# A change to a kernel

A Trainium2 kernel in Tile for eight cores. Each change is traced through the code before it is run; then its result is given, and at the end why.

## The inputs

From the reference program:

~~~python
kernel_name = 'mk_flamingo_gated_d1_seqx_r4_1289a8'
~~~

The reference program's inputs, by name, type and shape, before any split over the cores:

~~~text
x: bfloat16 [32, 128, 256]
ctx_1024: bfloat16 [32, 128, 256]
g_xattn: bfloat16 [1]
g_ffn: bfloat16 [1]
L0_xattn_w: bfloat16 [1, 1, 256]
L0_xattn_u: bfloat16 [1, 1, 256]
L0_ffn_clip_x: bfloat16 [1]
L0_ffn_clip_down: bfloat16 [1]
L0_ffn_w_gate: bfloat16 [704, 256]
L0_ffn_w_up: bfloat16 [704, 256]
L0_ffn_w_down: bfloat16 [256, 704]
~~~

## The kernel

This version passes the check below.

~~~python
from concourse import mybir
import concourse.bass as bass
from concourse.replica_groups import CoreAddress, get_dma_mask_from_physical, logical_to_physical_core_id
MESH = ("core_a", "core_b", "hbm")
F32 = mybir.dt.float32
BF = mybir.dt.bfloat16
F16 = mybir.dt.float16
ALU = mybir.AluOpType
AF = mybir.ActivationFunctionType
AX = mybir.AxisListType
POOL = mybir.EngineType.Pool
G = [list(range(8))]
MAGIC = 1536.0
EPS = 1e-5
def input_shard_spec():
    return {
        "x": (MESH, None, None),
        "ctx_1024": (None, None, MESH),
        "L0_xattn_w": (None, None, MESH),
        "L0_xattn_u": (None, None, MESH),
        "L0_ffn_w_gate": (MESH, None),
        "L0_ffn_w_up": (MESH, None),
        "L0_ffn_w_down": (MESH, None),
    }
def peers(arm):
    base = arm.logical - arm.logical % 8
    me = arm.logical % 8
    for d in (4, 5, 6, 7, 1, 2, 3):
        q = ((me // 4 if d < 4 else 1 - me // 4) * 4) + (me + d) % 4
        phys = logical_to_physical_core_id(base + q, arm.node_id_4)
        yield q, CoreAddress.from_physical(phys), get_dma_mask_from_physical(arm.pa.phys, phys)
def kernel(tc, ins, outs):
    nc = tc.nc
    V, S, P, T = nc.vector, nc.scalar, nc.gpsimd, nc.tensor
    x, ctx = ins["x"], ins["ctx_1024"]
    out = outs[0]
    from contextlib import ExitStack
    E = mybir.EngineType
    with ExitStack() as es:
        es.enter_context(tc.manual_schedule(engines={E.DVE, E.Activation, E.PE, E.SP, E.Pool}))
        sb = es.enter_context(tc.sbuf_pool(name="sb", bufs=1))
        big = es.enter_context(tc.psum_pool(name="big", bufs=4))
        ptr = es.enter_context(tc.psum_pool(name="ptr", bufs=2))
        psm = es.enter_context(tc.psum_pool(name="psm", bufs=2))
        def t(shape, dt, name):
            return sb.tile(shape, dt, name=name)
        S.preload_act_table_set("natural_log_exp_and_others")
        dif = t([128, 128], F32, "dif")
        P.iota(dif[:], pattern=[[1, 128]], base=0, channel_multiplier=-1, allow_small_or_imprecise_dtypes=True)
        wv = t([128, 32], BF, "wv")
        uv = t([128, 32], BF, "uv")
        ctxt = t([128, 32, 32], BF, "ctxt")
        xt = t([128, 4, 256], BF, "xt")
        par = t([128, 4], BF, "par")
        wgu = t([88, 2, 256], BF, "wgu")
        wd = t([32, 704], BF, "wd")
        nc.sync.dma_start(out=wv[:], in_=ins["L0_xattn_w"][:, :, :].rearrange("a b c -> (a b) c").to_broadcast([128, 32]))
        for q in range(2):
            nc.sync.dma_start(out=ctxt[:, 16 * q:16 * q + 16], in_=ctx[16 * q:16 * q + 16].rearrange("b t c -> t b c"))
        nc.sync.dma_start(out=uv[:], in_=ins["L0_xattn_u"][:, :, :].rearrange("a b c -> (a b) c").to_broadcast([128, 32]))
        nc.sync.dma_start(out=wgu[:, 0], in_=ins["L0_ffn_w_gate"][:, :])
        nc.sync.dma_start(out=wgu[:, 1], in_=ins["L0_ffn_w_up"][:, :])
        nc.sync.dma_start(out=xt[:], in_=x[:, :, :].rearrange("b t c -> t b c"))
        for i, n in enumerate(("g_xattn", "g_ffn", "L0_ffn_clip_x", "L0_ffn_clip_down")):
            nc.sync.dma_start(out=par[:, i:i + 1], in_=ins[n][:].unsqueeze(0).to_broadcast([128, 1]))
        nc.sync.dma_start(out=wd[:], in_=ins["L0_ffn_w_down"][:, :])
        pid = nc.sync.partition_id()
        wkv = t([128, 4, 32, 8], BF, "wkv")
        rcv = t([128, 4, 8, 4, 8], BF, "rcv")
        gmine = t([128, 2, 2, 88], BF, "gmine")
        gall = t([128, 2, 2, 8, 88], BF, "gall")
        dmine = t([128, 6, 32], BF, "dmine")
        dall = t([128, 8, 6, 32], BF, "dall")
        fin = t([128, 8, 4, 256], BF, "fin")
        a2a = tc.collective(replica_groups=G, shared_outs=[rcv[:]], sems=2)
        cc = a2a.__enter__()
        Dm = t([128, 128], F32, "Dm")
        idf = t([128, 128], F32, "idf")
        idb = t([128, 128], BF, "idb")
        idh = t([128, 128], F16, "idh")
        ones = t([1, 128], F32, "ones")
        nhalf = t([128, 4], F32, "nhalf")
        epst = t([128, 1], F32, "epst")
        lnh = t([128, 1], F32, "lnh")
        mag = t([128, 1], F32, "mag")
        junk = t([128, 512], BF, "junk")
        h = t([128, 6, 512], BF, "h")
        V.memset(junk[:].bitcast(F32), 0.0)
        V.memset(ones[:], 1.0)
        V.memset(nhalf[:], -0.5)
        V.memset(epst[:], EPS)
        V.memset(mag[:], MAGIC)
        V.memset(dmine[64:128, 5], 0.0)
        V.memset(h[64:128, 5], 0.0)
        V.scalar_tensor_tensor(Dm[:], dif[:], -1.0, dif[:], ALU.mult, ALU.max)
        V.tensor_scalar(Dm[:], Dm[:], -1.0, 0.0, ALU.add, ALU.max)
        def warm(n):
            d = big.tile([128, 512], F32, name="bank")
            for i in range(n):
                T.matmul(d[:], junk[:, 0:128], junk[:], start=True, stop=True, skip_group_check=True)
        arg = t([128, 32, 128], F32, "arg")
        K = t([128, 32, 128], BF, "K")
        X = t([128, 2, 32, 32], BF, "X")
        X2 = t([128, 2, 32, 32], BF, "X2")
        eu = t([128, 32], F32, "eu")
        eum = t([128, 32], BF, "eum")
        def mkarg(eng, a, b):
            eng.tensor_tensor(out=arg[:, a:b], in0=Dm[:].unsqueeze(1).to_broadcast([128, b - a, 128]),
                              in1=wv[:, a:b].unsqueeze(2).to_broadcast([128, b - a, 128]), op=ALU.mult)
        def mkK(a, b):
            S.activation(K[:, a:b], arg[:, a:b], AF.Exp)
        warm(15)
        mkarg(P, 20, 26)
        mkarg(P, 26, 32)
        mkarg(V, 0, 2)
        mkK(0, 2)
        mkarg(V, 2, 8)
        mkK(2, 8)
        mkarg(V, 8, 14)
        for q in range(2):
            S.activation(X[:, 0, 16 * q:16 * q + 16], ctxt[:, 16 * q:16 * q + 16], AF.Exp)
        S.activation(eu[:], uv[:], AF.Exp)
        V.tensor_scalar(idf[:], dif[:], 0.0, None, ALU.is_equal)
        V.tensor_copy(idb[:], idf[:])
        mkarg(V, 14, 20)
        mkK(8, 14)
        mkK(14, 20)
        for q in range(2):
            V.tensor_tensor(out=X[:, 1, 16 * q:16 * q + 16], in0=X[:, 0, 16 * q:16 * q + 16], in1=ctxt[:, 16 * q:16 * q + 16], op=ALU.mult)
        V.tensor_scalar(eum[:], eu[:], -1.0, None, ALU.add)
        for j in range(2):
            V.tensor_tensor(out=X2[:, j], in0=X[:, j], in1=eum[:].unsqueeze(1).to_broadcast([128, 32, 32]), op=ALU.mult)
        mkK(20, 26)
        mkK(26, 32)
        pe = t([128, 4], F32, "pe")
        S.activation(pe[:, 0:2], par[:, 0:2], AF.Exp, scale=2.0)
        S.activation(pe[:, 2:4], par[:, 2:4], AF.Exp, scale=-1.0)
        banks = {}
        def kmm(g):
            ps = big.tile([128, 8, 2, 32], F32, name="bank")
            for c in range(8):
                T.matmul(ps[:, c], K[:, 8 * g + c], X[:, :, :, 8 * g + c], start=c == 0, stop=False, skip_group_check=True)
            banks[g] = (ps, t([128, 8, 32], F32, f"lnd{g}"))
        def imm(g):
            T.matmul(banks[g][0][:].rearrange("p c j b -> p (c j) b"), idb[:], X2[:, :, :, 8 * g:8 * g + 8].rearrange("p j b c -> p c j b"), start=False, stop=True, skip_group_check=True)
        def ln(g):
            S.activation(banks[g][1][:], banks[g][0][:, :, 0], AF.Ln)
        def ex(g):
            S.activation(banks[g][1][:], banks[g][1][:], AF.Exp, scale=-1.0)
        def mul(g):
            ps, lnd = banks[g]
            V.scalar_tensor_tensor(wkv[:, g].rearrange("p b c -> p c b"), ps[:, :, 1], tg[:, 0:1], lnd[:], ALU.mult, ALU.mult)
        kmm(0), kmm(1), imm(0), imm(1), kmm(2), imm(2), kmm(3), imm(3)
        wmx = t([88, 2], F32, "wmx")
        wiv = t([88, 2], F32, "wiv")
        wq = t([88, 2, 256], F16, "wq")
        wqb = t([88, 2, 256], BF, "wqb")
        dmx = t([32, 1], F32, "dmx")
        div = t([32, 1], F32, "div")
        dsc = t([32, 1], F32, "dsc")
        dq = t([32, 704], F16, "dq")
        dqb = t([32, 704], BF, "dqb")
        st = t([128, 4, 6], F32, "st")
        mv = t([128, 4, 2], F32, "mv")
        rs = t([128, 4], F32, "rs")
        mrs = t([128, 4], F32, "mrs")
        tg = t([128, 2], F32, "tg")
        sc = t([128, 2], F32, "sc")
        V.tensor_reduce(wmx[:], wgu[:], AX.X, ALU.max, apply_absolute_value=True)
        V.tensor_copy(idh[:], idf[:])
        V.tensor_scalar(wmx[:], wmx[:], 1.0 / 127.0, None, ALU.mult)
        V.bn_stats(st[:, 0], xt[:, 0])
        V.reciprocal(wiv[:], wmx[:])
        V.bn_stats(st[:, 1], xt[:, 1])
        V.tensor_scalar(pe[:], pe[:], 1.0, None, ALU.add)
        V.bn_stats(st[:, 2], xt[:, 2])
        V.reciprocal(pe[:], pe[:])
        V.bn_stats(st[:, 3], xt[:, 3])
        V.tensor_scalar(tg[:], pe[:, 0:2], -2.0, 1.0, ALU.mult, ALU.add)
        V.tensor_scalar(sc[:], pe[:, 2:4], 1.0 / 127.0, None, ALU.mult)
        ln(0), ln(1), ex(0), ex(1), ln(2), ln(3), ex(2), ex(3)
        mul(0)
        for b in range(4):
            V.bn_aggr(mv[:, b], st[:, b])
        mul(1)
        S.activation(rs[:], mv[:, :, 1], AF.Ln, bias=epst[:])
        S.activation(rs[:], rs[:], AF.Exp, scale=-0.5)
        S.preload_act_table_set("sigmoid_and_others")
        mul(2)
        mul(3)
        V.scalar_tensor_tensor(mrs[:], mv[:, :, 0], -1.0, rs[:], ALU.mult, ALU.mult)
        for j in range(2):
            P.tensor_scalar(wq[:, j], wgu[:, j], wiv[:, j:j + 1], MAGIC, ALU.mult, ALU.add)
        for j in range(2):
            P.tensor_scalar(wqb[:, j], wq[:, j], -MAGIC, wmx[:, j:j + 1], ALU.add, ALU.mult)
        pt = ptr.tile([128, 544], BF, name="tr")
        for ht in range(2):
            for j in range(2):
                o = (ht * 2 + j) * 88
                T.transpose(pt[:, o:o + 88], wqb[:, j, 128 * ht:128 * ht + 128], idb[:88, :88])
        S.activation(gmine[:].rearrange("p a b c -> p (a b c)"), pt[:, 0:352], AF.Copy)
        V.tensor_reduce(dmx[:], wd[:], AX.X, ALU.max, apply_absolute_value=True)
        V.tensor_scalar(dmx[:], dmx[:], 1.0 / 127.0, None, ALU.mult)
        V.reciprocal(div[:], dmx[:])
        V.tensor_tensor(out=dsc[:], in0=dmx[:], in1=tg[:32, 1:2], op=ALU.mult)
        r1, l1 = cc.sems
        for arm in tc.SwitchCoreId([POOL], n=128):
            me = arm.logical % 8
            tot = 0
            for g in range(4):
                for q, tgt, mask in peers(arm):
                    cc.remote_dma(rcv[:, g, me], wkv[:, g, 4 * q:4 * q + 4], remote_sem=r1, local_sem=l1, pid=tgt.pnc, routing_id=tgt.rid, dma_engine_mask=mask)
                    tot += bin(mask).count("1")
            P.tensor_copy(rcv[:, :, me].rearrange("p g b c -> p g (b c)"), wkv[:, :, 4 * me:4 * me + 4].rearrange("p g b c -> p g (b c)"))
            cc.wait_inc(r1, tot, acquire=[rcv[:]])
            cc.wait_inc(l1, tot, acquire_for_writing=[wkv[:]])
        a2a.__exit__(None, None, None)
        wgt = tc.collective(replica_groups=G, shared_outs=[gall[:], dall[:]], sems=3, stream="w")
        cc = wgt.__enter__()
        r2, r3, l2 = cc.sems
        for arm in tc.SwitchCoreId([POOL], n=128):
            me = arm.logical % 8
            for q, tgt, mask in peers(arm):
                for ht in range(2):
                    for j in range(2):
                        cc.remote_dma(gall[:, ht, j, me], gmine[:, ht, j], remote_sem=r2, local_sem=l2, pid=tgt.pnc, routing_id=tgt.rid, dma_engine_mask=mask)
            P.tensor_copy(gall[:, :, :, me].rearrange("p a b c -> p (a b) c"), gmine[:].rearrange("p a b c -> p (a b) c"))
        P.tensor_scalar(dq[:], wd[:], div[:], MAGIC, ALU.mult, ALU.add)
        P.tensor_scalar(dqb[:], dq[:], -MAGIC, dsc[:], ALU.add, ALU.mult)
        for k in range(6):
            n = 128 if k < 5 else 64
            T.transpose(pt[:n, 352 + 32 * k:352 + 32 * k + 32], dqb[:, 128 * k:128 * k + n], idb[:32, :32])
        sgt = t([128, 4, 256], BF, "sgt")
        for b in range(4):
            S.activation(sgt[:, b].rearrange("p (g r c) -> p r g c", g=4, r=8), xt[:, b].rearrange("p (r g c) -> p r g c", r=8, g=4), AF.Sigmoid, scale=rs[:, b:b + 1], bias=mrs[:, b:b + 1])
        S.activation(dmine[:, 0:5].rearrange("p a b -> p (a b)"), pt[:, 352:512], AF.Copy)
        S.activation(dmine[:64, 5], pt[:64, 512:544], AF.Copy)
        x1 = t([128, 4, 256], BF, "x1")
        yy = t([128, 4, 256], BF, "yy")
        st2 = t([128, 4, 6], F32, "st2")
        mv2 = t([128, 4, 2], F32, "mv2")
        rs2 = t([128, 4], F32, "rs2")
        xn = t([128, 4, 256], F16, "xn")
        xd = t([128, 4, 256], F32, "xd")
        m1 = t([128, 4], F32, "m1")
        m1s = t([128, 4], F32, "m1s")
        m1r = t([128, 1], F32, "m1r")
        nm = t([128, 2], F32, "nm")
        nmr = t([128, 4], F32, "nmr")
        pT = [ptr.tile([128, 512], F16, name="tr") for _ in range(2)]
        def f1(b):
            V.tensor_tensor(out=yy[:, b].rearrange("p (q c) -> p q c", c=8), in0=sgt[:, b].rearrange("p (q c) -> p q c", c=8), in1=rcv[:, :, :, b].rearrange("p g r c -> p (g r) c"), op=ALU.mult)
        def split(ap):
            return ap.rearrange("p (r g c) -> p r g c", r=8, g=4)
        def f2(b):
            V.tensor_tensor(out=split(x1[:, b]), in0=split(xt[:, b]), in1=yy[:, b].rearrange("p (g r c) -> p r g c", g=4, r=8), op=ALU.add)
        def f3(b):
            V.bn_stats(st2[:, b], x1[:, b])
        def f4(b):
            V.bn_aggr(mv2[:, b], st2[:, b])
        def rstd(a):
            P.tensor_scalar(rs2[:, a:a + 2], mv2[:, a:a + 2, 1], EPS, None, ALU.add)
            P.tensor_tensor(out=rs2[:, a:a + 2], in0=rs2[:, a:a + 2], in1=nhalf[:, a:a + 2], op=ALU.pow)
        f1(0), f1(1), f2(0), f2(1), f3(0), f3(1), f4(0), f1(2), f4(1)
        V.tensor_scalar(nm[:], mv2[:, 0:2, 0], -1.0, None, ALU.mult)
        for b in range(2):
            S.activation(xd[:, b], x1[:, b], AF.Identity, bias=nm[:, b:b + 1])
        rstd(0)
        f1(3), f2(2), f2(3), f3(2), f3(3), f4(2), f4(3)
        V.tensor_scalar(xd[:, 2], x1[:, 2], mv2[:, 2, 0:1], None, ALU.subtract)
        V.tensor_scalar(xd[:, 3], x1[:, 3], mv2[:, 3, 0:1], None, ALU.subtract)
        for arm in tc.SwitchCoreId([POOL], n=128):
            me = arm.logical % 8
            tot = 0
            for q, tgt, mask in peers(arm):
                cc.remote_dma(dall[:, me], dmine[:], remote_sem=r3, local_sem=l2, pid=tgt.pnc, routing_id=tgt.rid, dma_engine_mask=mask)
                tot += bin(mask).count("1")
            P.tensor_copy(dall[:, me], dmine[:])
            cc.wait_inc(r2, 4 * tot, acquire=[gall[:]])
            cc.wait_inc(r3, tot, acquire=[dall[:]])
            cc.wait_inc(l2, 5 * tot, acquire_for_writing=[gmine[:], dmine[:]])
        wgt.__exit__(None, None, None)
        s1 = [t([1, 1], F32, f"s1{i}") for i in range(2)]
        s8 = [t([1, 8], F32, f"s8{i}") for i in range(2)]
        ids = [t([128, 128], F32, f"ids{i}") for i in range(2)]
        mx = tc.collective(replica_groups=G, shared_outs=[s8[0][:]], sems=1)
        cc = mx.__enter__()
        rstd(2)
        for i in range(2):
            P.tensor_tensor(out=ids[i][:], in0=idf[:], in1=sc[:, i:i + 1].to_broadcast([128, 128]), op=ALU.mult)
        V.tensor_reduce(m1[:], xd[:], AX.X, ALU.max, apply_absolute_value=True)
        V.tensor_tensor(out=m1s[:], in0=m1[:], in1=rs2[:], op=ALU.mult)
        V.tensor_reduce(m1r[:], m1s[:], AX.X, ALU.max)
        V.scalar_tensor_tensor(nmr[:], mv2[:, :, 0], -1.0, rs2[:], ALU.mult, ALU.mult)
        for b in range(4):
            S.activation(xn[:, b], x1[:, b], AF.Identity, scale=rs2[:, b:b + 1], bias=nmr[:, b:b + 1])
        S.preload_act_table_set("silu_and_others")
        def allmax(cc, m, i):
            pq = psm.tile([1, 128], F32, name="sm")
            T.matmul(pq[:], m[:], ids[i][:], start=True, stop=True)
            V.tensor_reduce(s1[i][:], pq[:], AX.X, ALU.max)
            (r,) = cc.sems
            inc = cc.remote_dma_broadcast_einops(s8[i][:], s1[i][:], remote_sem=r, repeat="R p f -> S p (R f)")
            cc.wait_inc(r, inc, acquire=[s8[i][:]])
        def allmax2(i):
            pb = psm.tile([128, 8], F32, name="sm")
            T.matmul(pb[:], ones[:], s8[i][:], start=True, stop=True)
            mm = t([128, 1], F32, f"mm{i}")
            iv = t([128, 1], F32, f"iv{i}")
            V.tensor_reduce(mm[:], pb[:], AX.X, ALU.max)
            V.reciprocal(iv[:], mm[:])
            return mm, iv
        warm(4)
        allmax(cc, m1r, 0)
        for b in range(4):
            for ht in range(2):
                T.transpose(pT[ht][:, 128 * b:128 * b + 128], xn[:, b, 128 * ht:128 * ht + 128], idh[:])
            warm(1)
        mx.__exit__(None, None, None)
        mx = tc.collective(replica_groups=G, shared_outs=[s8[1][:]], sems=1)
        cc = mx.__enter__()
        sx, ix = allmax2(0)
        warm(3)
        xq = t([128, 2, 512], F16, "xq")
        xqT = t([128, 2, 512], BF, "xqT")
        V.tensor_scalar(xq[:, 0], pT[0][:], ix[:], MAGIC, ALU.mult, ALU.add)
        S.activation(xq[:, 1], pT[1][:], AF.Identity, scale=ix[:], bias=mag[:])
        for ht in range(2):
            V.tensor_scalar(xq[:, ht], xq[:, ht], MAGIC + 127.0, MAGIC - 128.0, ALU.min, ALU.max)
            V.tensor_scalar(xqT[:, ht], xq[:, ht], -MAGIC, None, ALU.add)
        m2k = t([128, 3], F32, "m2k")
        ha = t([128, 4, 512], BF, "ha")
        gv = gall[:].rearrange("p a b r c -> p a b (r c)")
        for k in range(6):
            M = 128 if k < 5 else 64
            pgu = []
            for j in range(2):
                pg = big.tile([128, 512], F32, name="bank")
                for ht in range(2):
                    T.matmul(pg[:M], gv[:, ht, j, 128 * k:128 * k + M], xqT[:, ht], start=ht == 0, stop=ht == 1)
                pgu.append(pg)
            sgk = t([128, 512], F32, f"sgk{k}")
            S.activation(sgk[:M], pgu[0][:M], AF.Silu, scale=sx[:M])
            V.scalar_tensor_tensor(h[:M, k], pgu[1][:M], sx[:M], sgk[:M], ALU.mult, ALU.mult)
            if 0 < k < 5:
                S.activation(ha[:, k - 1], h[:, k - 1], AF.Abs)
            if 1 < k < 5:
                P.tensor_tensor(out=ha[:, k - 1].bitcast(mybir.dt.int16), in0=ha[:, k - 2].bitcast(mybir.dt.int16), in1=ha[:, k - 1].bitcast(mybir.dt.int16), op=ALU.max)
        V.tensor_reduce(m2k[:, 0:1], h[:, 4], AX.X, ALU.max, apply_absolute_value=True)
        V.tensor_reduce(m2k[:, 1:2], ha[:, 3], AX.X, ALU.max)
        V.tensor_reduce(m2k[:, 2:3], h[:, 5], AX.X, ALU.max, apply_absolute_value=True)
        m2 = t([128, 1], F32, "m2")
        V.tensor_reduce(m2[:], m2k[:], AX.X, ALU.max)
        allmax(cc, m2, 1)
        mx.__exit__(None, None, None)
        warm(5)
        fc = tc.collective(replica_groups=G, shared_outs=[fin[:, 1:]], sems=9)
        cc = fc.__enter__()
        sh, ih = allmax2(1)
        warm(3)
        hq = t([128, 6, 512], F16, "hq")
        hb = t([128, 6, 512], BF, "hb")
        hs = [slice(128 * b, 128 * b + 128) for b in range(4)]
        V.tensor_scalar(hq[:, :, hs[0]], h[:, :, hs[0]], ih[:], MAGIC, ALU.mult, ALU.add)
        for b in range(1, 4):
            S.activation(hq[:, :, hs[b]], h[:, :, hs[b]], AF.Identity, scale=ih[:], bias=mag[:])
        def quant(b):
            V.tensor_scalar(hq[:, :, hs[b]], hq[:, :, hs[b]], MAGIC + 127.0, MAGIC - 128.0, ALU.min, ALU.max)
            V.tensor_scalar(hb[:, :, hs[b]], hq[:, :, hs[b]], -MAGIC, None, ALU.add)
        quant(0)
        for b in range(4):
            po = big.tile([128, 256], F32, name="bank")
            for k in range(6):
                n = 128 if k < 5 else 64
                T.matmul(po[:].rearrange("p (r c) -> p r c", r=8), hb[:n, k, hs[b]], dall[:n, :, k], start=k == 0, stop=k == 5)
            if b < 3:
                quant(b + 1)
            V.scalar_tensor_tensor(fin[:, 0, b], po[:], sh[:], x1[:, b], ALU.mult, ALU.add)
        near, far, l5 = cc.sems[:4], cc.sems[4:8], cc.sems[8]
        for arm in tc.SwitchCoreId([POOL], n=128):
            me = arm.logical % 8
            n = {q: bin(mask).count("1") for q, tgt, mask in peers(arm)}
            if me == 0:
                cc.wait_entry_barrier(synchronizes=[fin[:, 1:]])
                for b in range(4):
                    cc.wait_inc(near[b], n[1] + n[2] + n[3], acquire=[fin[:, 1:4, b]])
                    cc.wait_inc(far[b], n[4] + n[5] + n[6] + n[7], acquire=[fin[:, 4:8, b]])
            else:
                for b in range(4):
                    for q, tgt, mask in peers(arm):
                        if q == 0:
                            cc.remote_dma(fin[:, me, b], fin[:, 0, b], remote_sem=(near if me < 4 else far)[b], local_sem=l5, pid=tgt.pnc, routing_id=tgt.rid, dma_engine_mask=mask)
                cc.wait_inc(l5, 4 * n[0], acquire_for_writing=[fin[:, 0]])
        fc.__exit__(None, None, None)
        ov = out[:, :, :].rearrange("(r f) t c -> f t r c", f=4)
        with tc.If(pid == 0):
            for b, a, z in ((0, 0, 1), (0, 1, 4), (1, 0, 1), (0, 4, 8), (1, 1, 4), (2, 0, 1), (1, 4, 8), (2, 1, 4), (3, 0, 1), (2, 4, 8), (3, 1, 4), (3, 4, 8)):
                nc.sync.dma_start(out=ov[b][:, a:z], in_=fin[:, a:z, b])
~~~

## The check

Each version is built for the chip and then run in the instruction-level simulator with its race detector on. The run must end, and the outputs must be finite and agree with the reference within bounds. A version can fail by a data race, a semaphore race, a deadlock, NaN or inf, wrong values, a read of memory that it has not written, or a refusal by the build. The simulator fills memory that was never written with NaN and refuses most reads of bytes that still belong to an earlier tile. Tile gives a tile its slot at its first write; tiles of one tag take their slots in the order in which the code first writes them, while other ready work may be reordered; a deadlock over slots is found when the kernel is built.

## Change 1, to the kernel above

~~~diff
--- before.py
+++ after.py
@@ -40,8 +40,8 @@
         es.enter_context(tc.manual_schedule(engines={E.DVE, E.Activation, E.PE, E.SP, E.Pool}))
         sb = es.enter_context(tc.sbuf_pool(name="sb", bufs=1))
         big = es.enter_context(tc.psum_pool(name="big", bufs=4))
+        pp = es.enter_context(tc.psum_pool(name="pp", bufs=2))
         ptr = es.enter_context(tc.psum_pool(name="ptr", bufs=2))
-        psm = es.enter_context(tc.psum_pool(name="psm", bufs=2))
         def t(shape, dt, name):
             return sb.tile(shape, dt, name=name)
         S.preload_act_table_set("natural_log_exp_and_others")
@@ -62,7 +62,7 @@
         nc.sync.dma_start(out=wgu[:, 1], in_=ins["L0_ffn_w_up"][:, :])
         nc.sync.dma_start(out=xt[:], in_=x[:, :, :].rearrange("b t c -> t b c"))
         for i, n in enumerate(("g_xattn", "g_ffn", "L0_ffn_clip_x", "L0_ffn_clip_down")):
-            nc.sync.dma_start(out=par[:, i:i + 1], in_=ins[n][:].unsqueeze(0).to_broadcast([128, 1]))
+            S.dma_start(out=par[:, i:i + 1], in_=ins[n][:].unsqueeze(0).to_broadcast([128, 1]))
         nc.sync.dma_start(out=wd[:], in_=ins["L0_ffn_w_down"][:, :])
         pid = nc.sync.partition_id()
         wkv = t([128, 4, 32, 8], BF, "wkv")
@@ -83,6 +83,7 @@
         epst = t([128, 1], F32, "epst")
         lnh = t([128, 1], F32, "lnh")
         mag = t([128, 1], F32, "mag")
+        cM = t([128, 128], BF, "cM")
         junk = t([128, 512], BF, "junk")
         h = t([128, 6, 512], BF, "h")
         V.memset(junk[:].bitcast(F32), 0.0)
@@ -90,12 +91,13 @@
         V.memset(nhalf[:], -0.5)
         V.memset(epst[:], EPS)
         V.memset(mag[:], MAGIC)
+        V.memset(cM[:], -MAGIC)
         V.memset(dmine[64:128, 5], 0.0)
         V.memset(h[64:128, 5], 0.0)
         V.scalar_tensor_tensor(Dm[:], dif[:], -1.0, dif[:], ALU.mult, ALU.max)
         V.tensor_scalar(Dm[:], Dm[:], -1.0, 0.0, ALU.add, ALU.max)
         def warm(n):
-            d = big.tile([128, 512], F32, name="bank")
+            d = ptr.tile([128, 512], F32, name="tr")
             for i in range(n):
                 T.matmul(d[:], junk[:, 0:128], junk[:], start=True, stop=True, skip_group_check=True)
         arg = t([128, 32, 128], F32, "arg")
@@ -110,21 +112,20 @@
         def mkK(a, b):
             S.activation(K[:, a:b], arg[:, a:b], AF.Exp)
         warm(15)
-        mkarg(P, 20, 26)
-        mkarg(P, 26, 32)
+        for a, b in ((16, 20), (20, 26), (26, 32)):
+            mkarg(P, a, b)
         mkarg(V, 0, 2)
         mkK(0, 2)
         mkarg(V, 2, 8)
         mkK(2, 8)
-        mkarg(V, 8, 14)
+        mkarg(V, 8, 16)
         for q in range(2):
             S.activation(X[:, 0, 16 * q:16 * q + 16], ctxt[:, 16 * q:16 * q + 16], AF.Exp)
         S.activation(eu[:], uv[:], AF.Exp)
         V.tensor_scalar(idf[:], dif[:], 0.0, None, ALU.is_equal)
         V.tensor_copy(idb[:], idf[:])
-        mkarg(V, 14, 20)
-        mkK(8, 14)
-        mkK(14, 20)
+        mkK(8, 16)
+        mkK(16, 20)
         for q in range(2):
             V.tensor_tensor(out=X[:, 1, 16 * q:16 * q + 16], in0=X[:, 0, 16 * q:16 * q + 16], in1=ctxt[:, 16 * q:16 * q + 16], op=ALU.mult)
         V.tensor_scalar(eum[:], eu[:], -1.0, None, ALU.add)
@@ -151,6 +152,9 @@
             ps, lnd = banks[g]
             V.scalar_tensor_tensor(wkv[:, g].rearrange("p b c -> p c b"), ps[:, :, 1], tg[:, 0:1], lnd[:], ALU.mult, ALU.mult)
         kmm(0), kmm(1), imm(0), imm(1), kmm(2), imm(2), kmm(3), imm(3)
+        xp = [pp.tile([128, 2, 256], F32, name="acc") for _ in range(2)]
+        for a in range(2):
+            T.matmul(xp[a][:].rearrange("p b c -> p (b c)"), idb[:], xt[:, 2 * a:2 * a + 2].rearrange("p b c -> p (b c)"), start=True, stop=False, skip_group_check=True)
         wmx = t([88, 2], F32, "wmx")
         wiv = t([88, 2], F32, "wiv")
         wq = t([88, 2, 256], F16, "wq")
@@ -167,25 +171,28 @@
         tg = t([128, 2], F32, "tg")
         sc = t([128, 2], F32, "sc")
         V.tensor_reduce(wmx[:], wgu[:], AX.X, ALU.max, apply_absolute_value=True)
+        V.bn_stats(st[:, 0], xt[:, 0])
+        V.tensor_scalar(wmx[:], wmx[:], 1.0 / 127.0, None, ALU.mult)
+        V.bn_stats(st[:, 1], xt[:, 1])
+        V.reciprocal(wiv[:], wmx[:])
+        V.bn_stats(st[:, 2], xt[:, 2])
+        V.bn_stats(st[:, 3], xt[:, 3])
         V.tensor_copy(idh[:], idf[:])
-        V.tensor_scalar(wmx[:], wmx[:], 1.0 / 127.0, None, ALU.mult)
-        V.bn_stats(st[:, 0], xt[:, 0])
-        V.reciprocal(wiv[:], wmx[:])
-        V.bn_stats(st[:, 1], xt[:, 1])
         V.tensor_scalar(pe[:], pe[:], 1.0, None, ALU.add)
-        V.bn_stats(st[:, 2], xt[:, 2])
+        V.bn_aggr(mv[:, 0], st[:, 0])
+        V.bn_aggr(mv[:, 1], st[:, 1])
         V.reciprocal(pe[:], pe[:])
-        V.bn_stats(st[:, 3], xt[:, 3])
+        V.bn_aggr(mv[:, 2], st[:, 2])
+        V.bn_aggr(mv[:, 3], st[:, 3])
         V.tensor_scalar(tg[:], pe[:, 0:2], -2.0, 1.0, ALU.mult, ALU.add)
         V.tensor_scalar(sc[:], pe[:, 2:4], 1.0 / 127.0, None, ALU.mult)
-        ln(0), ln(1), ex(0), ex(1), ln(2), ln(3), ex(2), ex(3)
-        mul(0)
-        for b in range(4):
-            V.bn_aggr(mv[:, b], st[:, b])
-        mul(1)
+        ln(0), ln(1), ex(0), ex(1), ln(2), ln(3)
         S.activation(rs[:], mv[:, :, 1], AF.Ln, bias=epst[:])
+        ex(2), ex(3)
         S.activation(rs[:], rs[:], AF.Exp, scale=-0.5)
         S.preload_act_table_set("sigmoid_and_others")
+        mul(0)
+        mul(1)
         mul(2)
         mul(3)
         V.scalar_tensor_tensor(mrs[:], mv[:, :, 0], -1.0, rs[:], ALU.mult, ALU.mult)
@@ -193,16 +200,11 @@
             P.tensor_scalar(wq[:, j], wgu[:, j], wiv[:, j:j + 1], MAGIC, ALU.mult, ALU.add)
         for j in range(2):
             P.tensor_scalar(wqb[:, j], wq[:, j], -MAGIC, wmx[:, j:j + 1], ALU.add, ALU.mult)
-        pt = ptr.tile([128, 544], BF, name="tr")
+        pt = ptr.tile([128, 352], BF, name="tr")
         for ht in range(2):
             for j in range(2):
                 o = (ht * 2 + j) * 88
                 T.transpose(pt[:, o:o + 88], wqb[:, j, 128 * ht:128 * ht + 128], idb[:88, :88])
-        S.activation(gmine[:].rearrange("p a b c -> p (a b c)"), pt[:, 0:352], AF.Copy)
-        V.tensor_reduce(dmx[:], wd[:], AX.X, ALU.max, apply_absolute_value=True)
-        V.tensor_scalar(dmx[:], dmx[:], 1.0 / 127.0, None, ALU.mult)
-        V.reciprocal(div[:], dmx[:])
-        V.tensor_tensor(out=dsc[:], in0=dmx[:], in1=tg[:32, 1:2], op=ALU.mult)
         r1, l1 = cc.sems
         for arm in tc.SwitchCoreId([POOL], n=128):
             me = arm.logical % 8
@@ -215,27 +217,32 @@
             cc.wait_inc(r1, tot, acquire=[rcv[:]])
             cc.wait_inc(l1, tot, acquire_for_writing=[wkv[:]])
         a2a.__exit__(None, None, None)
-        wgt = tc.collective(replica_groups=G, shared_outs=[gall[:], dall[:]], sems=3, stream="w")
+        wgt = tc.collective(replica_groups=G, shared_outs=[gall[:]], sems=2, stream="w")
         cc = wgt.__enter__()
-        r2, r3, l2 = cc.sems
+        V.tensor_copy(gmine[:].rearrange("p a b c -> p (a b c)"), pt[:])
+        V.tensor_reduce(dmx[:], wd[:], AX.X, ALU.max, apply_absolute_value=True)
+        V.tensor_scalar(dmx[:], dmx[:], 1.0 / 127.0, None, ALU.mult)
+        V.reciprocal(div[:], dmx[:])
+        V.tensor_tensor(out=dsc[:], in0=dmx[:], in1=tg[:32, 1:2], op=ALU.mult)
+        r2, l2 = cc.sems
         for arm in tc.SwitchCoreId([POOL], n=128):
             me = arm.logical % 8
+            tot = 0
             for q, tgt, mask in peers(arm):
                 for ht in range(2):
                     for j in range(2):
                         cc.remote_dma(gall[:, ht, j, me], gmine[:, ht, j], remote_sem=r2, local_sem=l2, pid=tgt.pnc, routing_id=tgt.rid, dma_engine_mask=mask)
+                tot += 4 * bin(mask).count("1")
             P.tensor_copy(gall[:, :, :, me].rearrange("p a b c -> p (a b) c"), gmine[:].rearrange("p a b c -> p (a b) c"))
+            cc.wait_inc(r2, tot, acquire=[gall[:]])
+            cc.wait_inc(l2, tot, acquire_for_writing=[gmine[:]])
+        wgt.__exit__(None, None, None)
         P.tensor_scalar(dq[:], wd[:], div[:], MAGIC, ALU.mult, ALU.add)
         P.tensor_scalar(dqb[:], dq[:], -MAGIC, dsc[:], ALU.add, ALU.mult)
-        for k in range(6):
-            n = 128 if k < 5 else 64
-            T.transpose(pt[:n, 352 + 32 * k:352 + 32 * k + 32], dqb[:, 128 * k:128 * k + n], idb[:32, :32])
         sgt = t([128, 4, 256], BF, "sgt")
         for b in range(4):
             S.activation(sgt[:, b].rearrange("p (g r c) -> p r g c", g=4, r=8), xt[:, b].rearrange("p (r g c) -> p r g c", r=8, g=4), AF.Sigmoid, scale=rs[:, b:b + 1], bias=mrs[:, b:b + 1])
-        S.activation(dmine[:, 0:5].rearrange("p a b -> p (a b)"), pt[:, 352:512], AF.Copy)
-        S.activation(dmine[:64, 5], pt[:64, 512:544], AF.Copy)
-        x1 = t([128, 4, 256], BF, "x1")
+        x1 = t([128, 4, 256], F32, "x1")
         yy = t([128, 4, 256], BF, "yy")
         st2 = t([128, 4, 6], F32, "st2")
         mv2 = t([128, 4, 2], F32, "mv2")
@@ -245,41 +252,35 @@
         m1 = t([128, 4], F32, "m1")
         m1s = t([128, 4], F32, "m1s")
         m1r = t([128, 1], F32, "m1r")
-        nm = t([128, 2], F32, "nm")
         nmr = t([128, 4], F32, "nmr")
         pT = [ptr.tile([128, 512], F16, name="tr") for _ in range(2)]
         def f1(b):
             V.tensor_tensor(out=yy[:, b].rearrange("p (q c) -> p q c", c=8), in0=sgt[:, b].rearrange("p (q c) -> p q c", c=8), in1=rcv[:, :, :, b].rearrange("p g r c -> p (g r) c"), op=ALU.mult)
-        def split(ap):
-            return ap.rearrange("p (r g c) -> p r g c", r=8, g=4)
+        def xb(b):
+            return xp[b // 2][:, b % 2]
         def f2(b):
-            V.tensor_tensor(out=split(x1[:, b]), in0=split(xt[:, b]), in1=yy[:, b].rearrange("p (g r c) -> p r g c", g=4, r=8), op=ALU.add)
+            T.matmul(xb(b).rearrange("p (r g c) -> p r g c", r=8, g=4), idb[:], yy[:, b].rearrange("p (g r c) -> p r g c", g=4, r=8), start=False, stop=True, skip_group_check=True)
         def f3(b):
-            V.bn_stats(st2[:, b], x1[:, b])
+            V.bn_stats(st2[:, b], xb(b))
         def f4(b):
             V.bn_aggr(mv2[:, b], st2[:, b])
+            S.activation(xd[:, b], xb(b), AF.Identity, scale=-1.0, bias=mv2[:, b, 0:1])
         def rstd(a):
             P.tensor_scalar(rs2[:, a:a + 2], mv2[:, a:a + 2, 1], EPS, None, ALU.add)
             P.tensor_tensor(out=rs2[:, a:a + 2], in0=rs2[:, a:a + 2], in1=nhalf[:, a:a + 2], op=ALU.pow)
-        f1(0), f1(1), f2(0), f2(1), f3(0), f3(1), f4(0), f1(2), f4(1)
-        V.tensor_scalar(nm[:], mv2[:, 0:2, 0], -1.0, None, ALU.mult)
-        for b in range(2):
-            S.activation(xd[:, b], x1[:, b], AF.Identity, bias=nm[:, b:b + 1])
+        for b in range(4):
+            f1(b)
+            f2(b)
+            if b > 1:
+                f3(b - 2)
+            if b > 2:
+                f4(b - 3)
+        f3(2)
+        f4(1)
         rstd(0)
-        f1(3), f2(2), f2(3), f3(2), f3(3), f4(2), f4(3)
-        V.tensor_scalar(xd[:, 2], x1[:, 2], mv2[:, 2, 0:1], None, ALU.subtract)
-        V.tensor_scalar(xd[:, 3], x1[:, 3], mv2[:, 3, 0:1], None, ALU.subtract)
-        for arm in tc.SwitchCoreId([POOL], n=128):
-            me = arm.logical % 8
-            tot = 0
-            for q, tgt, mask in peers(arm):
-                cc.remote_dma(dall[:, me], dmine[:], remote_sem=r3, local_sem=l2, pid=tgt.pnc, routing_id=tgt.rid, dma_engine_mask=mask)
-                tot += bin(mask).count("1")
-            P.tensor_copy(dall[:, me], dmine[:])
-            cc.wait_inc(r2, 4 * tot, acquire=[gall[:]])
-            cc.wait_inc(r3, tot, acquire=[dall[:]])
-            cc.wait_inc(l2, 5 * tot, acquire_for_writing=[gmine[:], dmine[:]])
-        wgt.__exit__(None, None, None)
+        f3(3)
+        f4(2)
+        f4(3)
         s1 = [t([1, 1], F32, f"s1{i}") for i in range(2)]
         s8 = [t([1, 8], F32, f"s8{i}") for i in range(2)]
         ids = [t([128, 128], F32, f"ids{i}") for i in range(2)]
@@ -288,94 +289,123 @@
         rstd(2)
         for i in range(2):
             P.tensor_tensor(out=ids[i][:], in0=idf[:], in1=sc[:, i:i + 1].to_broadcast([128, 128]), op=ALU.mult)
-        V.tensor_reduce(m1[:], xd[:], AX.X, ALU.max, apply_absolute_value=True)
+        for a in (0, 2):
+            V.tensor_reduce(m1[:, a:a + 2], xd[:, a:a + 2], AX.X, ALU.max, apply_absolute_value=True)
         V.tensor_tensor(out=m1s[:], in0=m1[:], in1=rs2[:], op=ALU.mult)
         V.tensor_reduce(m1r[:], m1s[:], AX.X, ALU.max)
         V.scalar_tensor_tensor(nmr[:], mv2[:, :, 0], -1.0, rs2[:], ALU.mult, ALU.mult)
-        for b in range(4):
-            S.activation(xn[:, b], x1[:, b], AF.Identity, scale=rs2[:, b:b + 1], bias=nmr[:, b:b + 1])
+        for b in (0, 1):
+            S.activation(xn[:, b], xb(b), AF.Identity, scale=rs2[:, b:b + 1], bias=nmr[:, b:b + 1])
         S.preload_act_table_set("silu_and_others")
         def allmax(cc, m, i):
-            pq = psm.tile([1, 128], F32, name="sm")
+            pq = big.tile([1, 128], F32, name="bank")
             T.matmul(pq[:], m[:], ids[i][:], start=True, stop=True)
             V.tensor_reduce(s1[i][:], pq[:], AX.X, ALU.max)
             (r,) = cc.sems
             inc = cc.remote_dma_broadcast_einops(s8[i][:], s1[i][:], remote_sem=r, repeat="R p f -> S p (R f)")
             cc.wait_inc(r, inc, acquire=[s8[i][:]])
         def allmax2(i):
-            pb = psm.tile([128, 8], F32, name="sm")
+            pb = big.tile([128, 8], F32, name="bank")
             T.matmul(pb[:], ones[:], s8[i][:], start=True, stop=True)
             mm = t([128, 1], F32, f"mm{i}")
             iv = t([128, 1], F32, f"iv{i}")
             V.tensor_reduce(mm[:], pb[:], AX.X, ALU.max)
             V.reciprocal(iv[:], mm[:])
             return mm, iv
-        warm(4)
+        gv = gall[:].rearrange("p a b r c -> p a b (r c)")
+        KN = [128] * 5 + [64]
+        pd = big.tile([128, 192], BF, name="bank")
+        for k, M in enumerate(KN):
+            T.transpose(pd[:M, 32 * k:32 * k + 32], dqb[:, 128 * k:128 * k + M], idb[:32, :32])
+        prs = big.tile([128, 6], F32, name="bank")
+        for k, M in enumerate(KN):
+            for ht in range(2):
+                T.matmul(prs[:M, k:k + 1], gv[:, ht, 0, 128 * k:128 * k + M], cM[:, 0:1], start=k + ht == 0, stop=ht == 1, skip_group_check=True)
         allmax(cc, m1r, 0)
-        for b in range(4):
+        for b in (2, 3):
+            V.tensor_scalar(xn[:, b], xb(b), mv2[:, b, 0:1], rs2[:, b:b + 1], ALU.subtract, ALU.mult)
+        for b in (0, 2, 1, 3):
             for ht in range(2):
                 T.transpose(pT[ht][:, 128 * b:128 * b + 128], xn[:, b, 128 * ht:128 * ht + 128], idh[:])
-            warm(1)
+        for a in range(2):
+            S.activation(x1[:, 2 * a:2 * a + 2], xp[a][:], AF.Copy)
+        V.tensor_copy(dmine[:, 0:5].rearrange("p a b -> p (a b)"), pd[:, 0:160])
+        V.tensor_copy(dmine[:64, 5], pd[:64, 160:192])
         mx.__exit__(None, None, None)
+        wgt = tc.collective(replica_groups=G, shared_outs=[dall[:]], sems=2, stream="w")
+        cc = wgt.__enter__()
+        r3, l3 = cc.sems
+        for arm in tc.SwitchCoreId([POOL], n=128):
+            me = arm.logical % 8
+            tot = 0
+            for q, tgt, mask in peers(arm):
+                cc.remote_dma(dall[:, me], dmine[:], remote_sem=r3, local_sem=l3, pid=tgt.pnc, routing_id=tgt.rid, dma_engine_mask=mask)
+                tot += bin(mask).count("1")
+            P.tensor_copy(dall[:, me], dmine[:])
+            cc.wait_inc(r3, tot, acquire=[dall[:]])
+            cc.wait_inc(l3, tot, acquire_for_writing=[dmine[:]])
+        wgt.__exit__(None, None, None)
         mx = tc.collective(replica_groups=G, shared_outs=[s8[1][:]], sems=1)
         cc = mx.__enter__()
         sx, ix = allmax2(0)
-        warm(3)
+        warm(4)
         xq = t([128, 2, 512], F16, "xq")
         xqT = t([128, 2, 512], BF, "xqT")
+        bg = t([128, 6], F32, "bg")
         V.tensor_scalar(xq[:, 0], pT[0][:], ix[:], MAGIC, ALU.mult, ALU.add)
         S.activation(xq[:, 1], pT[1][:], AF.Identity, scale=ix[:], bias=mag[:])
+        V.tensor_scalar(bg[:, 0:5], prs[:, 0:5], sx[:], None, ALU.mult)
+        V.tensor_scalar(xq[:, 0], xq[:, 0], MAGIC + 127.0, MAGIC - 128.0, ALU.min, ALU.max)
+        V.tensor_scalar(bg[:64, 5:6], prs[:64, 5:6], sx[:64], None, ALU.mult)
+        V.tensor_scalar(xq[:, 1], xq[:, 1], MAGIC + 127.0, MAGIC - 128.0, ALU.min, ALU.max)
         for ht in range(2):
-            V.tensor_scalar(xq[:, ht], xq[:, ht], MAGIC + 127.0, MAGIC - 128.0, ALU.min, ALU.max)
             V.tensor_scalar(xqT[:, ht], xq[:, ht], -MAGIC, None, ALU.add)
-        m2k = t([128, 3], F32, "m2k")
-        ha = t([128, 4, 512], BF, "ha")
-        gv = gall[:].rearrange("p a b r c -> p a b (r c)")
-        for k in range(6):
-            M = 128 if k < 5 else 64
+        m2k = t([128, 8], F32, "m2k")
+        hm = t([128, 512], mybir.dt.uint16, "hm")
+        hu = lambda k: h[:, k].bitcast(mybir.dt.uint16)
+        V.memset(m2k[:], 0.0)
+        for k, M in enumerate(KN):
             pgu = []
             for j in range(2):
                 pg = big.tile([128, 512], F32, name="bank")
                 for ht in range(2):
-                    T.matmul(pg[:M], gv[:, ht, j, 128 * k:128 * k + M], xqT[:, ht], start=ht == 0, stop=ht == 1)
+                    T.matmul(pg[:M], gv[:, ht, j, 128 * k:128 * k + M], (xq, xqT)[j][:, ht], start=ht == 0, stop=ht == 1)
                 pgu.append(pg)
             sgk = t([128, 512], F32, f"sgk{k}")
-            S.activation(sgk[:M], pgu[0][:M], AF.Silu, scale=sx[:M])
-            V.scalar_tensor_tensor(h[:M, k], pgu[1][:M], sx[:M], sgk[:M], ALU.mult, ALU.mult)
+            S.activation(sgk[:M], pgu[0][:M], AF.Silu, scale=sx[:M], bias=bg[:M, k:k + 1])
+            V.tensor_tensor_reduce(h[:M, k], pgu[1][:M], sgk[:M], sx[:M], 0.0, ALU.mult, ALU.max, m2k[:M, k:k + 1])
             if 0 < k < 5:
-                S.activation(ha[:, k - 1], h[:, k - 1], AF.Abs)
-            if 1 < k < 5:
-                P.tensor_tensor(out=ha[:, k - 1].bitcast(mybir.dt.int16), in0=ha[:, k - 2].bitcast(mybir.dt.int16), in1=ha[:, k - 1].bitcast(mybir.dt.int16), op=ALU.max)
-        V.tensor_reduce(m2k[:, 0:1], h[:, 4], AX.X, ALU.max, apply_absolute_value=True)
-        V.tensor_reduce(m2k[:, 1:2], ha[:, 3], AX.X, ALU.max)
-        V.tensor_reduce(m2k[:, 2:3], h[:, 5], AX.X, ALU.max, apply_absolute_value=True)
+                P.tensor_tensor(out=hm[:], in0=hu(0) if k == 1 else hm[:], in1=hu(k), op=ALU.max)
+        po = [pp.tile([128, 2, 256], F32, name="acc") for _ in range(2)]
+        for a in range(2):
+            for k, M in enumerate(KN):
+                T.matmul(po[a][:].rearrange("p b (r c) -> p b r c", r=8), cM[:M], dall[:M, :, k].unsqueeze(1).to_broadcast([M, 2, 8, 32]), start=k == 0, stop=False, skip_group_check=True)
+        V.tensor_reduce(m2k[:, 6:7], h[:, 5], AX.X, ALU.max, apply_absolute_value=True)
+        V.tensor_reduce(m2k[:, 7:8], hm[:].bitcast(BF), AX.X, ALU.max, apply_absolute_value=True)
         m2 = t([128, 1], F32, "m2")
         V.tensor_reduce(m2[:], m2k[:], AX.X, ALU.max)
         allmax(cc, m2, 1)
         mx.__exit__(None, None, None)
-        warm(5)
+        def down(b, k, w, start, stop):
+            T.matmul(po[b // 2][:, b % 2].rearrange("p (r c) -> p r c", r=8), w, dall[:KN[k], :, k], start=start, stop=stop, skip_group_check=True)
         fc = tc.collective(replica_groups=G, shared_outs=[fin[:, 1:]], sems=9)
         cc = fc.__enter__()
         sh, ih = allmax2(1)
-        warm(3)
         hq = t([128, 6, 512], F16, "hq")
-        hb = t([128, 6, 512], BF, "hb")
         hs = [slice(128 * b, 128 * b + 128) for b in range(4)]
-        V.tensor_scalar(hq[:, :, hs[0]], h[:, :, hs[0]], ih[:], MAGIC, ALU.mult, ALU.add)
-        for b in range(1, 4):
+        for b in (2, 3):
             S.activation(hq[:, :, hs[b]], h[:, :, hs[b]], AF.Identity, scale=ih[:], bias=mag[:])
         def quant(b):
+            if b < 2:
+                V.tensor_scalar(hq[:, :, hs[b]], h[:, :, hs[b]], ih[:], MAGIC, ALU.mult, ALU.add)
             V.tensor_scalar(hq[:, :, hs[b]], hq[:, :, hs[b]], MAGIC + 127.0, MAGIC - 128.0, ALU.min, ALU.max)
-            V.tensor_scalar(hb[:, :, hs[b]], hq[:, :, hs[b]], -MAGIC, None, ALU.add)
         quant(0)
         for b in range(4):
-            po = big.tile([128, 256], F32, name="bank")
             for k in range(6):
-                n = 128 if k < 5 else 64
-                T.matmul(po[:].rearrange("p (r c) -> p r c", r=8), hb[:n, k, hs[b]], dall[:n, :, k], start=k == 0, stop=k == 5)
+                down(b, k, hq[:KN[k], k, hs[b]], False, k == 5)
             if b < 3:
                 quant(b + 1)
-            V.scalar_tensor_tensor(fin[:, 0, b], po[:], sh[:], x1[:, b], ALU.mult, ALU.add)
+            V.scalar_tensor_tensor(fin[:, 0, b], po[b // 2][:, b % 2], sh[:], x1[:, b], ALU.mult, ALU.add)
         near, far, l5 = cc.sems[:4], cc.sems[4:8], cc.sems[8]
         for arm in tc.SwitchCoreId([POOL], n=128):
             me = arm.logical % 8
~~~

### Trace

1. Hunks in order.
   - Pools: `pp` (2) replaces `psm` (2).
   - The `par` loads move to `S.dma_start`.
   - `cM` is added, BF, holding -1536.
   - `warm` takes tag "tr" of `ptr`.
   - The `mkarg`/`mkK` ranges are recut.
   - `xp[0..1]`, tag "acc", accumulate xt.
   - The V and S statistics are reordered.
   - `pt` shrinks to 352 columns, and `gmine` is copied by V.
   - The first `wgt` holds only `gall`, with two semaphores and its waits inside.
   - `x1` becomes F32, `f2` becomes a matmul into `xp`, and `f4` writes `xd` on S.
   - `pq`, `pb`, `pd`, `prs` use tag "bank".
   - A second `wgt` carries `dall`.
   - The gate matmul takes biased `xq`, with `bg` as correction.
   - `h` comes from `tensor_tensor_reduce`; the max goes through `hm`.
   - `po[0..1]`, tag "acc", are seeded by `cM`; `hb` goes.

2. PSUM space. 4 + 2 + 2 banks make 8. `xp` is 2·256·4 = 2048 bytes, exactly one bank, and `po` is the same. SBUF loses `ha` (4096) and `hb` (6144) and gains 2048 for `x1`, 1024 for `hm` and 256 for `cM`, so it shrinks.

3. K ranges. arg: P writes 16–20, 20–26, 26–32; V writes 0–2, 2–8, 8–16. K: 0–2, 2–8, 8–16, 16–20, 20–26, 26–32. All 32 columns are written before `kmm(0)`…`kmm(3)` read 8g to 8g+7.

4. Does `xp` accumulate properly? `T.matmul(xp[a]..., start=True, stop=False)` writes all 512 columns of its bank, M=128. `f2(b)` has `start=False` on 256 of those columns. By the Trainium skill's PSUM page, `first_mm` clears the bits over the bank and sets those it writes; a later matmul without it adds where they are set. So the bank holds xt + yy. The permutation: `yy` as (g r c) is read p r g c, and the output splits (r g c), which matches the removed addition.

5. `f` loop by hand.
   - b=0: f1(0), f2(0). b=1: f1(1), f2(1). b=2: f1(2), f2(2), f3(0). b=3: f1(3), f2(3), f3(1), f4(0).
   - Then f3(2), f4(1), rstd(0), f3(3), f4(2), f4(3), and later rstd(2).
   - Each f4(b) follows f3(b), and rstd(0) has mv2 0 and 1.
   - `xd` is mean - x; only its absolute maximum is used.
   - V at f3(1) and S at f4(0) share bank `xp[0]`, where read against read would collide on the chip. Both go through one tile, and Tile serializes same-bank pairs of two engines within a tensor. The order follows the code, so no cycle arises.

6. Slots of "tr". First writes: d(15), pt, pT[0], pT[1], d(4). d(15) has no reader; pt's last reader is the `gmine` copy. At `warm(4)` both slots hold pT, whose readers (`xq[:, 0]` on V, `xq[:, 1]` on S) stand later in the code. Can that lock? PE stands at warm(4). The V reader needs `ix`, from `mm`, from `pb`, and the `pb` matmul precedes warm(4) on PE. The S reader also needs only `ix`, `pT[1]` and `mag`. Neither waits on anything PE issues after warm(4), so pT is released and PE continues. With each engine kept in its own order there is no cycle; only a strictly global order would make one, and the text says other ready work may be reordered.

7. Slots of "bank": kmm 0–3, pd, prs, pq, pb, then twelve pg, pq, pb. pd needs a K bank free, which `mul` gives. prs, the longest-lived, is read by the two `bg` lines before the pg loop. Four live at most: enough. For "acc", xp ends with `S.activation(x1..., xp[a])`, before `po` is first written.

8. `prs`: only k=0, ht=0 has start, M=128, so all four quadrants' bits are cleared. Column k at ht=0 finds a clear bit and overwrites; ht=1 adds. k=5 writes rows 0–63, and `bg[:64, 5:6]` reads only those. The Silu of k=5 uses `bg[:64]`. Value: -1536·Σw, against gate sums of w·(1536+q); index `0` in `gv[:, ht, 0]` is the gate, and `(xq, xqT)[0]` is `xq`. They cancel.

9. Is 1536+q preserved? F16 between 1024 and 2048 steps by 1, and the clamp keeps 1408 to 1663. -1536 is exact in BF. F16 against BF operands occurs in the gate and down matmuls; the Trainium skill gives no rule against it, and whether a builder check objects is not printed.

10. `po`: for each a, `cM[:M]` against `dall[:M, :, k]` repeated to [M,2,8,32] gives 512 columns. k=0 starts; k=1..5 add -1536·Σd. `down(b,k)` adds with start False, stop at k=5. Total Σ(hq-1536)·d, the old `hb` product. V reads half b=0 while PE would write b=1 in the same bank; the same-tile ordering puts `down(1, 0)` after the `fin` read of b=0.

11. `pd`: transposes write [M,32] at 32k, even runs on 4-byte boundaries. Reads are `pd[:, 0:160]` and `pd[:64, 160:192]`, so the unwritten rows 64–127 of the last block stay unread. `dmine[64:128, 5]` still has its memset.

12. Collective counts. First `wgt`: four sends per peer, `tot += 4 * bin(mask).count("1")`, waited on r2 and l2. Second: one send per peer, r3 and l3. Sends precede waits on Pool in every core. `dall` is first read after its acquire, `gall` by `prs` after its acquire. Stream "w" now opens twice in succession with one other collective, `mx`, between; the builder's handling of that is not printed, but the first is exited with all its waits met.

13. Cross-engine cycle? Pool's gall sends need the V copy, which needs PE's pt transposes, which need `wqb`, earlier on Pool. V does mul(0..3) before that copy, so a2a is fed. `dqb` is on Pool after the first wgt; `pd` waits for it; `rstd` follows it. `allmax` 0 uses mx's `cc` before it is rebound. The chain runs one way.

14. Maximum of |h|. `m2k[:, k]` takes the largest positive value per k (initial 0). Unsigned 16-bit max over k=0..4 picks the most negative where any exists, since the sign bit ranks above all positives; `apply_absolute_value` then gives its size. k=5 is reduced by absolute value over `h[:, 5]`, rows 64–127 zeroed. The eight columns cover everything, with `m2k` memset first. Trips: k=1 reads hu(0), hu(1); k=4 reads hm, hu(4). 16-bit integers are exact in fp32.

15. `tensor_tensor_reduce` takes one PSUM input and one SBUF input, which is legal. A [P,1] pointer as its scale is an argument whose acceptance no printed line shows.

16. `hq`: S fills b=2,3; `quant(0)` and `quant(1)` fill 0 and 1 on V, and each is clamped before `down(b)`. No use of `hb`, `ha`, `nm`, `split` or `psm` remains.

17. Weighing. No certain fault was met. The riskiest new access is `warm(4)` taking a pT slot, closed by the pT readers needing only `pb`, which PE issues earlier. Residual doubt lies with the builder: the pointer scale, the mixed 16-bit dtypes, and stream "w" used twice. The forecast is that the version passes.

Verdict before the run: it passes the check (chance of passing: 71 in 100).

### Result

The version passed the check.

## Why change 1 passed

A near version produced NaN or inf:

~~~text
concourse.bass_interp.WorkerFailure: Worker process crashed during simulation: 1 (exit code 1), 2 (exit code 1), 3 (exit code 1), 4 (exit code 1), 5 (exit code 1), 6 (exit code 1), 7 (exit code 1), 8 (exit code 1)
Worker 1 raised bass_rust.NonfiniteError: tr_279 has 45056 nan elements, 100%
(The other workers' errors are in this exception's `raised`, and on stderr.)
~~~

From that version to this one (the hunks that bear on the fault; 8 others are left out):

~~~diff
--- before.py
+++ after.py
@@ -178,9 +179,4 @@
         V.bn_stats(st[:, 3], xt[:, 3])
         V.tensor_copy(idh[:], idf[:])
-        pt = ptr.tile([128, 352], BF, name="tr")
-        for ht in range(2):
-            for j in range(2):
-                o = (ht * 2 + j) * 88
-                T.transpose(pt[:, o:o + 88], wqb[:, j, 128 * ht:128 * ht + 128], idb[:88, :88])
         V.tensor_scalar(pe[:], pe[:], 1.0, None, ALU.add)
         V.bn_aggr(mv[:, 0], st[:, 0])
@@ -205,4 +201,9 @@
         for j in range(2):
             P.tensor_scalar(wqb[:, j], wq[:, j], -MAGIC, wmx[:, j:j + 1], ALU.add, ALU.mult)
+        pt = ptr.tile([128, 352], BF, name="tr")
+        for ht in range(2):
+            for j in range(2):
+                o = (ht * 2 + j) * 88
+                T.transpose(pt[:, o:o + 88], wqb[:, j, 128 * ht:128 * ht + 128], idb[:88, :88])
         r1, l1 = cc.sems
         for arm in tc.SwitchCoreId([POOL], n=128):
~~~

The easy place to break is the weight transpose. `T.transpose(pt[:, o:o + 88], wqb[:, j, ...], ...)` reads `wqb`, whose only writer is `P.tensor_scalar(wqb[:, j], wq[:, j], -MAGIC, wmx[:, j:j + 1], ALU.add, ALU.mult)`. Dependencies follow the order in which the code writes the instructions, so a read written first has no producer to wait for. In this version the `pt` block stands after both `wqb` writes, so PE waits for Pool. `gmine` then takes all 352 columns of `pt`.

The near version wrote the `pt` block among the statistics, after `V.tensor_copy(idh[:], idf[:])`, ahead of the `wq` loop and the `wqb` loop. The message fits exactly: a tile of tag `tr` with 45056 NaN, 100%, and 128 · 352 = 45056. All four transposes read memory never written, which the simulator fills with NaN. The message names the tile, not the reader; the code supplies the rest. In the kernel before the change the block also stood after the `wqb` writes. The near version's later differences are not tested by its run, which stopped here. On a chip (not run) such a transpose would take stale bytes.

The trace in hindsight. Step 13 decided it: "PE's pt transposes, which need `wqb`, earlier on Pool" is the order that the near version lacked, though step 17 ranked `warm(4)` as riskier.

Step 12 is false in "Sends precede waits on Pool in every core" and in the first collective being "exited with all its waits met". In this kernel `cc.wait_inc` declares a count for the buffers it names and itself holds no engine. The `prs` matmuls are the first to wait for `gall`, and the down-projection seeds into `po` the first to wait for `dall`.

Step 6 partly guessed at the builder, and steps 9, 15 and 12 left open the mixed 16-bit operands, the pointer scale and stream "w" opened twice. The build and run settle that the checker accepts all four; nothing about the chip follows. The recounted banks, bytes and ranges hold.

To carry over. When a block of transposes is moved among other engines' work, check that every write of its input is printed above it: a read written before its producer gets no dependency on it and takes unwritten memory.
